# A change to a kernel

A Trainium2 kernel in raw Bass. Each change is traced through the code before it is run; then its result is given, and at the end why.

## The inputs

From the reference program:

~~~python
kernel_name = 'mk_decoder_preln_d1_seqx_r4_7a3bfb'
~~~

The reference program's inputs, by name, type and shape:

~~~text
x: float32 [32, 100, 256]
ctx_1024: float32 [32, 361, 256]
mask_SxS2_ik0: int32 [100, 361]
L0_attn_ln_w: float32 [256]
L0_attn_ln_b: float32 [256]
L0_attn_in_proj_w: float32 [1288, 256]
L0_attn_conv_w: float32 [768, 4]
L0_attn_conv_b: float32 [768]
L0_attn_A_log: float32 [8]
L0_attn_D: float32 [8]
L0_attn_dt_bias: float32 [8]
L0_attn_gamma: float32 [512]
L0_attn_out_proj_w: float32 [256, 512]
L0_xattn_Wq: float32 [16, 256, 16]
L0_xattn_Wk: float32 [16, 256, 16]
L0_xattn_Wv: float32 [16, 256, 16]
L0_xattn_Wo: float32 [256, 256]
L0_ffn_Wg: float32 [256, 8]
L0_ffn_W1: float32 [8, 256, 512]
L0_ffn_W2: float32 [8, 512, 256]
~~~

## The kernel

This version passes the check below. Parts that the changes do not touch are left out, as marked.

~~~python
from contextlib import ExitStack
import numpy as np
import concourse.bass as bass
from concourse import mybir
F32 = mybir.dt.float32
F32R = mybir.dt.float32r
I32 = mybir.dt.int32
ACT = mybir.ActivationFunctionType
ALU = mybir.AluOpType
AX = mybir.AxisListType
P = 128
SEQS, L, D = 32, 100, 256
# ... lines 13 to 35 left out
def mamba_block(nc, x_res, t, later, routing):
    with ExitStack() as ctx:
# ... lines 38 to 53 left out
        after = sb("after", [L, L])
# ... lines 55 to 169 left out
        def _(sp):
# ... lines 171 to 191 left out
            later.load(sp)
            routing.load(sp)
# ... lines 194 to 549 left out
PAIRS, PL = NH // 2, 2 * DK
TERMS = 3
QW = 256
MASKED = -1e30
class CrossConstants:
# ... lines 555 to 586 left out
    def load(self, sp):
        t = self.t
        loads = [
            (self.w_raw[:, 0], t["wk"].rearrange("(k p) n -> p k n", p=P)),
            (self.w_raw[:, 1], t["wv"].rearrange("(k p) n -> p k n", p=P)),
            (self.mask_raw[0:NH, :], t["mask"][0:NH, :]), (self.mask_raw[NH:NH + L, :], t["mask"]),
            (self.mask_row[:], t["mask"]), (self.pick_raw[:], t["pick"]), (self.place[:], t["place"]),
            (self.shift_raw[:], t["shift"]), (self.ident[:], t["ident"]),
            (self.wq[:], t["wq"].rearrange("(k p) n -> p k n", p=P)),
            (self.wo[:], t["wo"].rearrange("(k p) n -> p k n", p=P)),
        ]
        assert len(loads) == self.LOADS
        for dst, src in loads:
            sp.dma_start(dst, src).then_inc(self.loaded, 16)
        for n in range(2):
            self.load_context(sp, n, n)
# ... lines 603 to 634 left out
def cross_block(nc, x_res, x_out, constants, routing, split, key_turn, query_turn):
    with ExitStack() as ctx:
# ... lines 637 to 659 left out
        queries = pair("queries", [TERMS * PL, PAIRS, QW], F32R)
# ... lines 661 to 672 left out
        act_chi = sem("act_chi")
        p_clo = sem("p_clo")
# ... lines 675 to 678 left out
        pe_nt = sem("pe_nt")
        act_nt = sem("act_nt")
        pe_q = sem("pe_q")
        act_qhi = sem("act_qhi")
        v_q = sem("v_q")
        p_zero = sem("p_zero")
        k_out = sem("k_out")
        q_out = sem("q_out")
        kq_in = [sem(f"kq_in{i}") for i in range(2)]
        pe_k = sem("pe_k")
        act_khi = sem("act_khi")
        v_klo = sem("v_klo")
        pe_v = sem("pe_v")
        act_v = sem("act_v")
        pe_max = sem("pe_max")
        v_max = sem("v_max")
        pe_maxt = sem("pe_maxt")
        v_shift = sem("v_shift")
        pe_score = sem("pe_score")
        act_exp = sem("act_exp")
        pe_pv = sem("pe_pv")
        act_o = sem("act_o")
        pe_ot = sem("pe_ot")
        v_rden = sem("v_rden")
        v_on = sem("v_on")
        pe_ont = sem("pe_ont")
        act_ont = sem("act_ont")
        pe_wo = sem("pe_wo")
        v_x2 = sem("v_x2")
        STEPS = 2 * len(ROWS)
        NC = len(ROWS)
        TURNS = TERMS + 2 * TERMS
        KEY_TERM = (0, 1, 0)
        QUERY_TERM = (0, 0, 1)
        def after(m, p, k):
            return m + (p + k) // 2, (p + k) % 2
        def at(m, p):
            return 2 * m + p
        def pipeline(eng, prologue, sequence):
            prologue()
            for m in range(SEQS // 2):
                sequence(m, 0)
                sequence(m, 1)
        def q_psum():
            return psum[:, MISC, 0:KD * L].rearrange("p (k l) -> p k l", k=KD)
        max_t = psum[0:NH, O, NG * L:NG * L + L]
        def score_pairs(banks):
            return banks.rearrange("p (j q) -> p j q", q=QW)[:, :, 0:2 * L]
        def has(m, p, k):
            return type(m) is not int or 0 <= 2 * m + p + k < SEQS
        block = ctx.enter_context(nc.Block())
        @block.sync
        def _(sp):
            def load(m, p):
                constants.load_context(sp, at(m, p), p)
            def store_turn(m, p):
                n = at(m, p)
                if has(m, p, -2):
                    sp.wait_ge(kq_in[p], 16 * TURNS * m)
                sp.wait_ge(v_klo, KD * (n + 1))
                for term, src in enumerate((k_hi, k_lo)):
                    sp.dma_start(key_turn[p, term].rearrange("(k q) c -> q k c", q=P), src[:].bitcast(F32)
                                 ).then_inc(k_out, 16)
                sp.wait_ge(v_q, n + 1)
                for term, src in enumerate((q_hi, q_lo)):
                    sp.dma_start(query_turn[p, term].rearrange("(k q) l -> q k l", q=P), src[:].bitcast(F32)
                                 ).then_inc(q_out, 16)
            def load_turn(m, p):
                n = at(m, p)
                if has(m, p, -2):
                    sp.wait_ge(pe_score, STEPS * (n - 1))
                sp.wait_ge(k_out, 32 * (n + 1))
                for i in range(TERMS):
                    sp.dma_start(keys[p][PL * i:PL * (i + 1)].bitcast(F32),
                                 key_turn[p, KEY_TERM[i]].rearrange("(r i) c -> i r c", i=PL)).then_inc(kq_in[p], 16)
                sp.wait_ge(q_out, 32 * (n + 1))
                for i in range(TERMS):
                    for j in range(2):
                        rows = slice(PL * i + DK * j, PL * i + DK * (j + 1))
                        sp.dma_start(queries[p][rows, :, j * L:(j + 1) * L].bitcast(F32),
# ... lines 759 to 771 stand in the diff
                    m2, p2 = after(m, p, 2)
                    sp.wait_ge(act_chi, at(m2, p2) + 1)
                    sp.wait_ge(p_clo, at(m2, p2) + 1)
                    load(*after(m, p, 4))
                if has(m, p, 2):
                    store_turn(*after(m, p, 2))
                    load_turn(*after(m, p, 2))
                if has(m, p, -1):
                    mb, pb = after(m, p, -1)
                    sp.wait_ge(v_x2, at(mb, pb) + 1)
                    sp.dma_start(x_out[at(mb, pb)], x_res[:, at(mb, pb), :]).then_inc(x2_out, 16)
                s = at(m, p)
                if s % 2 and s < SEQS - 1:
                    weights.load(sp, s // 2 + 1)
                if s == SEQS - 1:
                    weights.keep(sp, weights.PIECES - 1)
            pipeline(sp, lambda: None, sequence)
            sp.wait_ge(v_x2, SEQS)
            sp.dma_start(x_out[SEQS - 1], x_res[:, SEQS - 1, :]).then_inc(x2_out, 16)
            sp.wait_ge(x2_out, 16 * SEQS)
            sp.wait_ge(weights.kept, 32 * weights.PIECES)
        @block.tensor
        def _(pe):
            pe.wait_ge(constants.ready, constants.steps)
            def split_product(out, a_hi, a_lo, b_hi, b_lo, start, stop):
                pe.matmul(out, a_hi, b_hi, start=start, stop=False)
                pe.matmul(out, a_lo, b_hi, start=False, stop=False)
                return pe.matmul(out, a_hi, b_lo, start=False, stop=stop)
            def norm_transposes(m, p):
                n = at(m, p)
                pe.wait_ge(v_norm, n + 1)
                if n >= 4:
                    pe.wait_ge(v_x2, n - 3)
                elif n >= 1:
                    pe.wait_ge(v_q, n)
                for k in range(KD):
                    last = pe.transpose(psum[:, MISC, k * L:(k + 1) * L], normed[p][:, k * P:(k + 1) * P],
                                        ident[0:L, 0:L])
                last.then_inc(pe_nt, 1)
            def project_q(m, p):
                pe.wait_ge(act_nt, at(m, p) + 1)
                for k in range(KD):
                    for d in range(KD):
                        last = pe.matmul(psum[:, MISC, k * L:(k + 1) * L], wq[:, d, k * P:(k + 1) * P],
                                         norm_t[:, d, :], start=d == 0, stop=d == KD - 1)
                last.then_inc(pe_q, 1)
            def project_k(m, p):
                n = at(m, p)
                pe.wait_ge(p_clo, n + 1)
                if n >= 2:
                    pe.wait_ge(v_max, NH * (n - 1))
                if n == 1:
                    pe.wait_ge(act_v, NC)
                for k in range(KD):
                    cols = slice(k * P, (k + 1) * P)
                    for d in range(KD):
                        last = split_product(psum[:, KV + k, 0:CP], w_hi[:, 0, d, cols], w_lo[:, 0, d, cols],
                                             ctx_hi[p][:, d, :], ctx_lo[p][:, d, :], d == 0, d == KD - 1)
                    last.then_inc(pe_k, 1)
            def project_v(m, p, c):
                n = at(m, p)
                if c < 2 and n == 0:
                    pe.wait_ge(v_klo, c + 1)
                elif c < 2 and has(m, p, 1):
                    pe.wait_ge(v_klo, KD * (n + 1) + c + 1)
                elif c < 2:
                    pe.wait_ge(v_max, NH * n)
                else:
                    pe.wait_ge(act_v, NC * n + 1)
                start, rows = ROWS[c]
                for d in range(KD):
                    last = split_product(psum[0:rows, KV + c % 2, 0:D], ctx_hi[p][:, d, start:start + rows],
                                         ctx_lo[p][:, d, start:start + rows], w_hi[:, 1, d, :], w_lo[:, 1, d, :],
                                         d == 0, d == KD - 1)
                last.then_inc(pe_v, 1)
            def max_scores(m, p, heads):
                n = at(m, p)
                for h in heads:
                    if h == 0:
                        pe.wait_ge(kq_in[p], 16 * TURNS * (m + 1))
# ... lines 852 to 858 left out
                    pe.matmul(psum[0:L, KV + (h + 1) % 2, 0:CP], queries[p][:, r, j * L:(j + 1) * L],
# ... lines 860 to 866 left out
            def scores(m, p, i, halves=(0, 1)):
# ... lines 868 to 872 left out
                for half in halves:
# ... lines 874 to 876 left out
                    for j in range(2):
                        pe.matmul(out[:, QW * j:QW * (j + 1)], keys[p][:, 2 * g + j, cols],
                                  queries[p][:, 2 * g + j, :], start=j == 0, stop=False)
# ... lines 880 to 992 left out
        def _(act):
            act.wait_ge(constants.ready, constants.steps)
            def split_context(m, p):
# ... lines 996 to 998 left out
                act.copy(ctx_hi[p][:], ctx_raw[p][:]).then_inc(act_chi, 1)
# ... lines 1000 to 1019 left out
                    "p (h d) -> p h d", h=NH)).then_inc(act_v, 1)
            def exps(m, p, i):
                n = at(m, p)
                pr, c = i // NC, i % NC
                rows = ROWS[c][1]
                act.wait_ge(pe_score, STEPS * n + i + 1)
                if c == 0 and has(m, p, -1):
                    act.wait_ge(pe_pv, 2 * n - 1 + pr)
                first = SCORE + 2 * (i % 2)
                act.activation(probs[pr][0:rows, c, :].rearrange("p (a b) -> p a b", b=2 * L),
                               score_pairs(psum[0:rows, first:first + 2, :].rearrange("p h q -> p (h q)")),
                               ACT.Exp).then_inc(act_exp, 1)
            def o_copy(m, p):
                n = at(m, p)
                act.wait_ge(pe_pv, 2 * (n + 1))
                if has(m, p, -1):
                    act.wait_ge(pe_ot, n)
                act.copy(o_t[:], psum[:, O, 0:NG * L].rearrange("p (g l) -> p g l", g=NG)).then_inc(act_o, 1)
            def on_copy(m, p):
                n = at(m, p)
                act.wait_ge(pe_ont, n + 1)
                act.copy(on_t[:], psum[:, MISC, 0:KD * L].rearrange("p (k l) -> p k l", k=KD)).then_inc(act_ont, 1)
            def prologue():
                split_context(0, 0)
                key_copy(0, 0)
                norm_copy(0, 0)
                queries_high(0, 0)
                split_context(0, 1)
                for c in range(NC):
                    value_copy(0, 0, c)
                key_copy(0, 1)
                norm_copy(0, 1)
                queries_high(0, 1)
                split_context(1, 0)
            def sequence(m, p):
                nxt = after(m, p, 1) if has(m, p, 1) else None
                prv = after(m, p, -1) if has(m, p, -1) else None
                aft = after(m, p, 2) if has(m, p, 2) else None
                if aft:
                    key_copy(*aft)
                    norm_copy(*aft)
                exps(m, p, 0)
                if aft:
                    queries_high(*aft)
                exps(m, p, 1)
                if nxt:
                    value_copy(*nxt, 0)
                    value_copy(*nxt, 1)
                routing.scalar_piece(act, at(m, p), psum[:, O, :])
                if nxt:
                    value_copy(*nxt, 2)
                exps(m, p, 2)
                if has(m, p, 3):
                    split_context(*after(m, p, 3))
                exps(m, p, 3)
                s = at(m, p)
                if s % 2 == 0:
                    weights.high(act, s // 2)
                if prv:
                    on_copy(*prv)
                exps(m, p, 4)
                exps(m, p, 5)
                if not nxt:
                    routing.shares(act, 6)
                o_copy(m, p)
            pipeline(act, prologue, sequence)
            on_copy(SEQS // 2 - 1, 1)
            for k in range(KD):
                routing.turned_copy(act, 7, k, psum[:, SCORE + k, :])
        @block.gpsimd
        def _(pool):
            pool.wait_ge(constants.ready, constants.steps)
            def split_context(m, p):
                n = at(m, p)
                pool.wait_ge(act_chi, n + 1)
                pool.tensor_tensor(ctx_lo[p][:], ctx_raw[p][:], ctx_hi[p][:].bitcast(F32), ALU.subtract
                                   ).then_inc(p_clo, 1)
            def power(m, p):
                pool.wait_ge(v_var, at(m, p) + 1)
                pool.tensor_tensor(rstd[:], var_eps[:], neg_half[:], ALU.pow).then_inc(p_rstd, 1)
            def prologue():
# ... lines 1101 to 1107 stand in the diff
                split_context(1, 0)
            def sequence(m, p):
                if has(m, p, 3):
                    power(*after(m, p, 3))
                    split_context(*after(m, p, 3))
                s = at(m, p)
                if s % 2 == 0:
                    weights.low(pool, s // 2)
                if s < SEQS - 1:
                    routing.gpsimd_piece(pool, s)
                else:
                    routing.scatter(pool, 5, range(3, UNITS))
                    routing.scatter(pool, 6, range(0, 2))
                    routing.power(pool, 7)
                    routing.scatter(pool, 6, range(2, 4))
                    routing.power(pool, 8)
                    routing.scatter(pool, 6, range(4, UNITS))
            pipeline(pool, prologue, sequence)
        @block.vector
        def _(dve):
            dve.wait_ge(constants.ready, constants.steps)
            routing.set_up(dve)
            def statistics(m, p):
                n = at(m, p)
                dve.bn_stats(stats[:], x_res[:, n, :]).then_inc(v_ln, 1)
                wait_before(dve, idle[:, 0:1], [(v_ln, 2 * n + 1)])
                dve.bn_aggr(mean_var[:], stats[:]).then_inc(v_ln, 1)
                dve.wait_ge(v_ln, 2 * n + 2)
                dve.tensor_scalar(var_eps[:], mean_var[:, 1:2], EPS, None, ALU.add).then_inc(v_var, 1)
            def normalize(m, p):
                n = at(m, p)
                dve.wait_ge(p_rstd, n + 1)
                if has(m, p, -2):
                    dve.wait_ge(pe_nt, n - 1)
                dve.tensor_scalar(normed[p][:], x_res[:, n, :], mean_var[:, 0:1], rstd[:, 0:1], ALU.subtract,
                                  ALU.mult).then_inc(v_norm, 1)
            def key_low(m, p):
                n = at(m, p)
                for k in range(KD):
                    dve.wait_ge(act_khi, KD * n + k + 1)
                    if has(m, p, -1):
                        dve.wait_ge(k_out, 32 * n)
                    dve.tensor_tensor(k_lo[:, k, :], psum[:, KV + k, 0:CP], k_hi[:, k, :].bitcast(F32), ALU.subtract
                                      ).then_inc(v_klo, 1)
            def queries_low(m, p):
                n = at(m, p)
                dve.wait_ge(act_qhi, n + 1)
                if has(m, p, -1):
                    dve.wait_ge(q_out, 32 * n)
                dve.scalar_tensor_tensor(q_lo[:], q_psum(), 0.25, q_hi[:].bitcast(F32), ALU.mult, ALU.subtract
                                         ).then_inc(v_q, 1)
            def maxima(m, p, heads):
                n = at(m, p)
                for h in heads:
                    if h == 0 and has(m, p, -1):
                        dve.wait_ge(pe_maxt, n)
                    dve.wait_ge(pe_max, NH * n + h + 1)
                    dve.tensor_tensor_reduce(out=scored[h % 2][:], in0=psum[0:L, KV + (h + 1) % 2, 0:CP], in1=bias_row[:],
                                             scale=1.0, scalar=-3e38, op0=ALU.add, op1=ALU.max,
                                             accum_out=row_max[:, h:h + 1]).then_inc(v_max, 1)
            def place_shift(m, p):
                n = at(m, p)
                dve.wait_ge(pe_maxt, n + 1)
                if has(m, p, -2):
                    dve.wait_ge(pe_score, STEPS * (n - 1))
                dve.tensor_tensor(shift[p][0:NH, :].rearrange("h (j l) -> h j l", j=HG),
                                  bc_mid(max_t, HG), bc_last(place[:], L), ALU.mult
                                  ).then_inc(v_shift, 1)
            def normalize_o(m, p):
                n = at(m, p)
                src = psum[0:L, MISC, :].rearrange("l (h w) -> l h w", h=NH)
                dve.wait_ge(pe_ot, n + 1)
                dve.reciprocal(rden[:], src[:, :, DK]).then_inc(v_rden, 1)
                dve.wait_ge(v_rden, 2 * n + 1)
                dve.tensor_scalar(rden[:], rden[:], keep_row[:, 0:1], None, ALU.mult).then_inc(v_rden, 1)
                dve.wait_ge(v_rden, 2 * n + 2)
                dve.tensor_tensor(o_n[:], src[:, :, 0:DK], bc_last(rden[:], DK), ALU.mult).then_inc(v_on, 1)
            def residual(m, p):
                n = at(m, p)
                dve.wait_ge(pe_wo, n + 1)
                dve.tensor_tensor(x_res[:, n, :], psum[0:L, MISC, 0:D], x_res[:, n, :], ALU.add).then_inc(v_x2, 1)
            def prologue():
# ... lines 1190 to 1247 left out
class Routing:
# ... lines 1249 to 1262 left out
        self.before = sb("before", [L, L], BF16)
# ... lines 1264 to 1307 left out
    def load(self, sp):
        t = self.t
        for dst, src in ((self.wg[:], t["wg"].rearrange("(k p) e -> p k e", p=P)), (self.iota[:], t["iota"][0:L, :]),
                         (self.token[:], t["token"]), (self.before_raw[:], t["before"]),
                         (self.region_raw[:], t["region"]), (self.ident[:], t["ident"]),
                         (self.steps[:], t["block"])):
            sp.dma_start(dst, src).then_inc(self.loaded, 16)
        tiles = self.slots.rearrange("(j p) c -> p j c", p=P)
        n = SLOTS // P
        step = 67
        for j in range(0, n, step):
            sp.dma_start(tiles[:, j:j + step, :], t["empty"].unsqueeze(1).to_broadcast([P, step, ROW])
                         ).then_inc(self.emptied, 16)
        sp.dma_start(self.acc[TOKENS:, :], t["empty"][:, 0:D]).then_inc(self.emptied, 16)
        self.empties = 16 * (n // step + 1)
# ... lines 1323 to 1510 left out
class WeightSplit:
# ... lines 1512 to 1523 left out
    def load(self, sp, i):
        e, second = divmod(i, 2)
        if i:
            self.keep(sp, i - 1)
        src = self.t["w2" if second else "w1"][e].rearrange("(k p) n -> p k n", p=P)
        sp.dma_start(self.raw[:].rearrange("p (k n) -> p k n", k=src.shape[1]), src).then_inc(self.raw_in, 16)
# ... lines 1530 to 1888 left out
~~~

## The check

Each version is built for the chip and then run in the instruction-level simulator with its race detector on. The run must end, and the outputs must be finite and agree with the reference within bounds. A version can fail by a data race, a semaphore race, a deadlock, NaN or inf, wrong values, a read of memory that it has not written, or a refusal by the build. The simulator fills memory that was never written with NaN and refuses most reads of bytes that still belong to an earlier tile.

## Change 1, to the kernel above

~~~diff
--- before.py
+++ after.py
@@ -759,13 +759,13 @@
                                      query_turn[p, QUERY_TERM[i]].rearrange("(r j d) l -> j d r l", j=2, d=DK)[j]
                                      ).then_inc(kq_in[p], 16)
             for n in range(2):
-                sp.wait_ge(act_chi, n + 1)
-                sp.wait_ge(p_clo, n + 1)
-                load(1, n)
                 store_turn(0, n)
                 if n == 0:
                     sp.wait_ge(p_zero, 2)
                 load_turn(0, n)
+                sp.wait_ge(act_chi, n + 1)
+                sp.wait_ge(p_clo, n + 1)
+                load(1, n)
             weights.load(sp, 0)
             def sequence(m, p):
                 if has(m, p, 4):
@@ -1101,7 +1101,7 @@
                 split_context(0, 0)
                 power(0, 0)
                 for i in range(2):
-                    pool.memset(queries[i][:].bitcast(F32), 0.0).then_inc(p_zero, 1)
+                    pool.memset(queries[i][:, :, 2 * L:QW].bitcast(F32), 0.0).then_inc(p_zero, 1)
                 power(0, 1)
                 split_context(0, 1)
                 power(1, 0)
~~~

### Trace

1. Hunk by hunk.
 - Hunk 1 (sync queue, the loop `for n in range(2):` before `weights.load(sp, 0)`): the waits on `act_chi` and `p_clo` and `load(1, n)` move from in front of `store_turn(0, n)` to behind `load_turn(0, n)`. Touched: the `ctx_raw` slots, `key_turn`, `query_turn`, `k_out`, `q_out`, `kq_in`.
 - Hunk 2 (GpSimd prologue): the memset of `queries[i]` shrinks from the whole tile to `[:, :, 2 * L:QW]`. Touched: `queries[0]`, `queries[1]`, `p_zero`.

2. Hunk 1, does the new order close a cycle? Trip n=0: the queue now begins with `store_turn(0, 0)`, where `has(0, 0, -2)` is false, so it waits for `v_klo` >= KD and `v_q` >= 1. KD is D/P = 2, so `v_klo` >= 2. Those come from `key_low(0, 0)` and `queries_low(0, 0)`, fed by `key_copy(0, 0)`, `norm_copy(0, 0)` and `queries_high(0, 0)` on the scalar queue. These stand before that queue's `split_context(1, 0)`, the first printed user of context 2. `project_k(0, 0)` needs `p_clo` >= 1, from the context that `constants.load` already fetched. Nothing printed there needs `load(1, 0)`.

3. Trip n=1: `store_turn(0, 1)` needs `v_klo` >= 4 and `v_q` >= 2. `project_k(0, 1)` waits for `p_clo` >= 2 and `act_v` >= NC; `key_low(0, 1)` waits for `k_out` >= 32 and `queries_low(0, 1)` for `q_out` >= 32, both from the stores of trip 0. Scalar work for turn 1 again precedes `split_context(1, 0)`, and by then `load(1, 0)` has been issued. On GpSimd `split_context(1, 0)` is the last prologue entry, behind `split_context(0, 1)` and the memsets, so `p_clo` >= 2 does not depend on it. The tensor and vector prologues are left out; on the printed lines no cycle forms.

4. Are the moved loads still guarded? `load(1, 0)` overwrites `ctx_raw[0]` only after `act_chi` >= 1 and `p_clo` >= 1, the two readers of that slot; `load(1, 1)` after values 2. The waits moved along with the load. Order of later loads stays: `load(2, 0)` in `sequence(0, 0)` comes after both. This hunk only delays traffic.

5. Hunk 2, the operand first. Each memset now covers 56 columns (200 to 255) per pair, on all TERMS * PL partitions, in SBUF, with the same 4-byte bitcast. GpSimd may write SBUF. `p_zero` still reaches 2, so `sp.wait_ge(p_zero, 2)` is met.

6. Which bytes of `queries[p]` does anything else write? The DMA of `load_turn` writes `queries[p][rows, :, j * L:(j + 1) * L]` with `rows = slice(PL * i + DK * j, PL * i + DK * (j + 1))`. With PL = 2 * DK:
 - j=0: partitions PL*i to PL*i+DK-1, columns 0 to 99.
 - j=1: partitions PL*i+DK to PL*i+2*DK-1, columns 100 to 199.
 So for every term i the loads fill a block diagonal. The off-diagonal blocks, j=0 rows at columns 100 to 199 and j=1 rows at columns 0 to 99, get nothing from the DMA. The full memset was what wrote them. Columns 200 to 255 are now the only zeroed part.

7. Does anything read the off-diagonal blocks? `max_scores` passes `queries[p][:, r, j * L:(j + 1) * L]` as a matmul operand over all partitions: for j=0 that is columns 0 to 99 including the j=1 rows. `scores` passes `queries[p][:, 2 * g + j, :]`, all rows and all 256 columns. Both contract over every partition, so the zeros were doing the separation of the two heads of a pair. `max_scores(0, 0)` waits only for `kq_in[0]` >= 144, nine DMAs of 16 (3 for keys, 6 for queries), and those do not cover these blocks.

8. Could another line write them? The other printed writers of `queries` are none: `queries_high` and `queries_low` work on `q_hi` and `q_lo`. The tile is allocated by `pair("queries", ...)` in this block's own context. The cross-head blocks are unwritten under this name, holding NaN fill or whatever an earlier block's tensor left there.

9. What does the reader meet? At h=0 of turn 0 the first maximum matmul takes in unwritten bytes. If they are NaN and the read goes through, the PSUM scores and the softmax turn NaN; if they are an earlier tensor's bytes, the read is of another tensor's data. Either way it is a read of memory this block never wrote, on every schedule.

10. Weighing: the reordering of hunk 1 is expected to hold, with its guards intact. The narrowed memset leaves half of each pair's 200 used columns unwritten before the first `max_scores`, with certainty. The forecast is a failure by a read of unwritten memory, first met at that matmul; NaN downstream is the next most likely name for it.

Verdict before the run: it reads memory that it has not written, or goes out of bounds (chance of passing: 3 in 100).

### Result

The version read memory that it had not written, or went out of bounds.

~~~text
RuntimeError: Attempt to read data for sbuf tensor queries0 (id: 134) accessed memory that's potentially conflicting with
  - xbc0 (line 39, 
~~~

## Why change 1 failed

Another version passed the same check. Against the failing version:

~~~diff
--- before.py
+++ after.py
@@ -760,8 +760,7 @@
                                      ).then_inc(kq_in[p], 16)
             for n in range(2):
                 store_turn(0, n)
-                if n == 0:
-                    sp.wait_ge(p_zero, 2)
+                sp.wait_ge(p_zero, n + 1)
                 load_turn(0, n)
                 sp.wait_ge(act_chi, n + 1)
                 sp.wait_ge(p_clo, n + 1)
@@ -1100,10 +1099,10 @@
             def prologue():
                 split_context(0, 0)
                 power(0, 0)
-                for i in range(2):
-                    pool.memset(queries[i][:, :, 2 * L:QW].bitcast(F32), 0.0).then_inc(p_zero, 1)
+                pool.memset(queries[0][:].bitcast(F32), 0.0).then_inc(p_zero, 1)
                 power(0, 1)
                 split_context(0, 1)
+                pool.memset(queries[1][:].bitcast(F32), 0.0).then_inc(p_zero, 1)
                 power(1, 0)
                 split_context(1, 0)
             def sequence(m, p):
~~~

The cause is `pool.memset(queries[i][:, :, 2 * L:QW]...)`, which zeroes only columns 200 to 255. `load_turn` fills columns `j * L:(j + 1) * L` on rows `PL * i + DK * j` to `PL * i + DK * (j + 1)` alone: columns 0 to 99 for j=0, 100 to 199 for j=1. The opposite blocks, half the bytes of columns 0 to 199, had the full memset as their only printed writer.

`max_scores` takes `queries[p][:, r, j * L:(j + 1) * L]` and `scores` takes `queries[p][:, 2 * g + j, :]`, both over all partitions, so both take in those blocks. The message names `queries0` and the other tensor, `xbc0`, but no reading instruction. The likely first one is the `max_scores` matmul of turn 0, whose one printed wait is for `kq_in[p]`.

The deciding rule comes from the check's text and the message: most reads of bytes that still belong to an earlier tensor are refused until they are written. Hunk 2 cures it: `pool.memset(queries[0][:]...)` and `pool.memset(queries[1][:]...)` zero whole tiles again.

On a chip the results would be wrong too (not run): the Trainium skill's TensorE page gives `lhsT.T @ rhs`, a sum over partitions, so stale values times the other head's keys would be added to the scores.

The trace in hindsight. Steps 6 and 7 decided it: the block-diagonal rows and columns written by the DMAs, against matmul operands over all partitions. The count 16 * 9 = 144 and the columns 0 to 99, 100 to 199 and 200 to 255 recount correctly.

Step 10 is false in "half of each pair's 200 used columns unwritten": all 200 columns are used, and each lacks half its partitions, so half the bytes are missing.

Step 9 left open NaN fill or an earlier tensor's bytes; the message settles the latter, `xbc0`. Step 3 rested on left-out tensor and vector prologues; the passing version keeps the moved `load(1, n)` behind `load_turn(0, n)`, so that reordering passes the simulator. Step 8's "printed writers" also rested on printed lines only. Step 7's "waits only for `kq_in[0]`" is not supported either: lines 852 to 858 of `max_scores`, which follow that wait, are left out. No second fault was named.

To carry over. When a memset is narrowed to the columns that no load covers, check the loads by partition as well as by column: a block-diagonal fill leaves blocks that a matmul over all partitions still reads.
